# A change to a kernel

A Trainium2 kernel in raw Bass. Each change is traced through the code before it is run; then its result is given, and at the end why.

## The inputs

From the reference program:

~~~python
kernel_name = 'mk_perceiver_d1_seqx_r4_e59c96'
~~~

The reference program's inputs, by name, type and shape:

~~~text
x: float32 [2, 256, 256]
ctx_1024: float32 [2, 4096, 256]
itok_BxS_0_255: int32 [2, 256]
L0_xattn_Wqkv: float32 [4, 768, 256]
L0_xattn_bqkv: float32 [4, 768]
L0_xattn_Wo: float32 [4, 256, 256]
L0_xattn_bo: float32 [4, 256]
L0_xattn_Wq_c: float32 [4, 256, 256]
L0_xattn_Wkv_c: float32 [4, 512, 256]
L0_xattn_Wo_c: float32 [4, 256, 256]
L0_xattn_Wg: float32 [4, 1024, 256]
L0_xattn_Wu: float32 [4, 1024, 256]
L0_xattn_Wd: float32 [4, 256, 1024]
L0_xattn_n1: float32 [4, 256]
L0_xattn_n2: float32 [4, 256]
L0_xattn_n3: float32 [4, 256]
L0_xattn_nf: float32 [256]
L0_attn_wq: float32 [256, 256]
L0_attn_wkv: float32 [512, 256]
L0_attn_wo: float32 [256, 256]
L0_attn_gamma: float32 [256]
L0_attn_beta: float32 [256]
L0_ffn_w_gate: float32 [1024, 256]
L0_ffn_w_up: float32 [1024, 256]
L0_ffn_w_down: float32 [256, 1024]
~~~

## The kernel

This version passes the check below. Parts that the changes do not touch are left out, as marked.

~~~python
import math
from contextlib import ExitStack
import concourse.bass as bass
from concourse import mybir
F32 = mybir.dt.float32
F32R = mybir.dt.float32r
BF16 = mybir.dt.bfloat16
I32 = mybir.dt.int32
ALU = mybir.AluOpType
ACT = mybir.ActivationFunctionType
AX_X = mybir.AxisListType.X
P = 128
B, L, D = 2, 256, 256
H, HD = 16, 16
NL = 4
S_CTX = 4096
LOOKBACK = 128
F = 1024
QT = L // P
KT = D // P
HT = H // KT
FT = F // P
NBLK = S_CTX // P
RMS_EPS, LN_EPS = 1e-6, 1e-5
NEG = -1e30
NO_MAX = 3e38
MAGIC = 12582912.0
# ... lines 28 to 30 left out
WC_G, WC_U, WC_D, WC_N = 0, KT * F, 2 * KT * F, 2 * KT * F + FT * D
C_ID, C_CAUSAL, C_PAR, C_COS, C_SIN, C_IOTA, C_BAND = 0, 128, 256, 258, 290, 322, 450
C_HALF = 450 + QT * 128
# ... lines 34 to 36 left out
SG_H = 4
STRIP = 32
# ... lines 39 to 41 left out
RING = 3
ABS_CHUNKS = 4
NORMS = 3
GRP = [(q, r) for q in range(QT) for r in range(SG_H)]
# ... lines 46 to 51 stand in the diff
        return False, b, min(j, 1), (range(4), range(2), range(2, 4))[j]
    return True, (r - SELF_ROUNDS) // 2, None, range(2) if r % 2 == 0 else range(2, 4)
def cross_head(s, a):
    return 8 * (s % 2) + 2 * a + s // 2
def max_row(s):
    return (HD if s // 2 == 0 else 0) + s % 2
HIDDEN = [(b, f) for b in range(B) for f in range(FT)]
HIDDEN_BESIDE = [(0, 0), (1, FT - 1)]
HIDDEN_QUAD = [u for u in HIDDEN if u not in HIDDEN_BESIDE]
def perceiver(nc, x_in, ctx_in, seg_in, wa_in, wb_in, wc_in, nrm_in, bias_in, vec_in, wt_in, wf_in, const_in, out):
    stack = ExitStack()
    with stack:
        def sb(name, shape, dt=F32):
            return stack.enter_context(nc.sbuf_tensor(name, shape, dt))
        def ps(name, n):
            return stack.enter_context(nc.psum_tensor(name, [P, n], F32))
        def sem(name):
            return stack.enter_context(nc.semaphore(name))
        X0 = sb("X0", [P, 4, D])
        XE = sb("XE", [P, 4, D + 2])
        HE = sb("HE", [P, 4, D + 2])
        X, hs = XE[:, :, 0:D], HE[:, :, 0:D]
# ... lines 74 to 78 left out
        bias = sb("bias", [P, 4 * D])
        vec = bias[:, 0:3 * D]
        WT = WAB[:, 0:KT * 4 * D]
# ... lines 82 to 86 left out
        identB = sb("identB", [P, P], BF16)
        causB = sb("causB", [P, P], BF16)
# ... lines 89 to 109 left out
        XQ = [QO[:, b, :] for b in range(B)]
# ... lines 111 to 116 left out
        oT = [sb(f"oT{b}", [P, KT, L]) for b in range(B)]
# ... lines 118 to 143 left out
        bst = sb("bst", [P, 8, QT, 6])
        mv = sb("mv", [P, 8, QT, 2])
        lve = sb("lve", [P, 8, QT])
        lrs = sb("lrs", [P, 8, QT])
        ones = sb("ones", [P, P])
# ... lines 149 to 155 stand in the diff
        xq = XQ[0].bitcast(BF16).rearrange("p (t n) -> p t n", t=4)
        xqT = [XQ[1][:, b * 256:(b + 1) * 256].bitcast(BF16).rearrange("p (k n) -> p k n", k=KT) for b in range(B)]
        am = sb("am", [P, 4, 4])
        am2 = sb("am2", [P, 4, 4])
        sgu = sb("sgu", [P, 4, 3])
# ... lines 161 to 165 left out
        c_ld, seg_ld, vec_ld = sem("c_ld"), sem("seg_ld"), sem("vec_ld")
        x_ld = [sem(f"x_ld{b}") for b in range(B)]
        wa_ld, wb_ld, wc_ld, nrm_ld, bias_ld = sem("wa_ld"), sem("wb_ld"), sem("wc_ld"), sem("nrm_ld"), sem("bias_ld")
        wt_ld, wf_ld, ct_ld, g_ct_ld = sem("wt_ld"), sem("wf_ld"), sem("ct_ld"), sem("g_ct_ld")
        d_full = [sem(f"d_full{i}") for i in range(DBANKS)]
        d_free = [sem(f"d_free{i}") for i in range(DBANKS)]
        consts_set, pads_set, nb_set, seg_set = sem("consts_set"), sem("pads_set"), sem("nb_set"), sem("seg_set")
        ss_set, ms_set, rstd_set, h_set, x_set, x_kept = ([sem(f"{n}{b}") for b in range(B)] for n in ("ss_set", "ms_set", "rstd_set", "h_set", "x_set", "x_kept"))
        cos_set, sin_set, qr_set, xbo_set = ([sem(f"{n}{b}") for b in range(B)] for n in ("cos_set", "sin_set", "qr_set", "xbo_set"))
        s_full, s_max, t_full, t_exp, causal_set, rl_set = (
            sem(n) for n in ("s_full", "s_max", "t_full", "t_exp", "causal_set", "rl_set"))
        mask_cmp, mask_set = sem("mask_cmp"), sem("mask_set")
        wh_set, wl_set, hh_set, hx_set = (sem(n) for n in ("wh_set", "wl_set", "hh_set", "hx_set"))
        g_rel, g_cmp, g_mask, g_kv_full, g_kv_set, g_kt_full, g_kt_set = (
            sem(n) for n in ("g_rel", "g_cmp", "g_mask", "g_kv_full", "g_kv_set", "g_kt_full", "g_kt_set"))
        g_init, g_s_full, g_bmax, g_max, g_exp, g_t_full, g_t_copied, g_pv_done = (
            sem(n) for n in ("g_init", "g_s_full", "g_bmax", "g_max", "g_exp", "g_t_full", "g_t_copied", "g_pv_done"))
        g_dm, g_nmr, g_al, g_lr, g_lsum, g_scaled, g_added, g_rl, g_out = (
            sem(n) for n in ("g_dm", "g_nmr", "g_al", "g_lr", "g_lsum", "g_scaled", "g_added", "g_rl", "g_out"))
        sg_set, gu_full, hid_set = sem("sg_set"), sem("gu_full"), sem("hid_set")
        ln_var, ln_rstd, an_set, xn_set, beta_set, xq_set = ([sem(f"{n}{b}") for b in range(B)] for n in
            ("ln_var", "ln_rstd", "an_set", "xn_set", "beta_set", "xq_set"))
        x_part = [sem(f"x_part{b}") for b in range(B)]
        v_step, key_sin_set = sem("v_step"), sem("key_sin_set")
        qe_set = [sem(f"qe_set{b}") for b in range(B)]
        ws_full, sig_set, wpv_done, vz_set, band_set = sem("ws_full"), sem("sig_set"), sem("wpv_done"), sem("vz_set"), sem("band_set")
        qg_full, qg_free, qu_full, qu_free = sem("qg_full"), sem("qg_free"), sem("qu_full"), sem("qu_free")
        gq_scale_set, gq_scaled = sem("gq_scale_set"), sem("gq_scaled")
# ... lines 194 to 199 stand in the diff
        half = const[:, C_HALF:C_HALF + 2]
        row = const[:, C_ROW:C_ROW + 4]
        cos = const[:, C_COS:C_COS + QT * HD].rearrange("p (t d) -> p t d", t=QT)
        sin = const[:, C_SIN:C_SIN + QT * HD].rearrange("p (t d) -> p t d", t=QT)
# ... lines 204 to 210 left out
        Wd = WC[:, WC_D:WC_N].rearrange("p (k n) -> p k n", k=FT)
        Wt = WT.rearrange("p (w k n) -> p w k n", w=4, k=KT)
# ... lines 213 to 218 left out
        def next_bank(l, use):
            uses[l, use] = len(uses)
        def bank(l, use):
            return psD[uses[l, use] % DBANKS]
        def full(l, use):
            return d_full[uses[l, use] % DBANKS]
        def free(l, use):
            return d_free[uses[l, use] % DBANKS]
        def filled(l, use):
            return full(l, use), uses[l, use] // DBANKS + 1
        def free_for(l, use):
            return free(l, use), uses[l, use] // DBANKS + 1
        def emptied(l, use):
            return free(l, use), uses[l, use] // DBANKS + 2
# ... lines 233 to 246 left out
        def block_of(b, t, w, s):
            at = ((t * 2 + w) * H + SG_H * s) * STRIP
            return QKRF[b][:, at:at + P]
        def GU(t):
            return AQ[t // 2][:, (t % 2) * 2048:(t % 2) * 2048 + F]
        def GR(t):
            return AQ[t // 2][:, (t % 2) * 2048 + F:(t % 2) * 2048 + 2 * F]
        def GQ(t):
            return AT[t // 2][:, :, :].rearrange("p f n -> p (f n)").bitcast(BF16)[:, (t % 2) * 2048:(t % 2) * 2048 + F]
        def GQT(t):
            return AT[t // 2][:, :, :].rearrange("p f n -> p (f n)").bitcast(BF16)[:, (t % 2) * 2048 + F:(t % 2) * 2048 + 2 * F]
        block = stack.enter_context(nc.Block())
        @block.tensor
        def _(pe):
# ... lines 261 to 321 left out
            def scores(l, r):
# ... lines 323 to 350 left out
                for n, s in enumerate(ss):
                    for q in range(QT) if cross else (t,):
                        at, keys = ((2 * n + q) * P, P) if cross else (n * (t + 1) * P, (t + 1) * P)
# ... lines 354 to 370 left out
            def scores_T(l, r):
# ... lines 372 to 385 left out
                else:
                    for n, s in enumerate(ss):
                        for k in range(t + 1):
                            at = (n * (t + 1) + k) * P
# ... lines 390 to 393 left out
            def pv(l, r):
# ... lines 395 to 403 left out
                pe.wait_ge(*free_for(l, use))
# ... lines 405 to 410 left out
                else:
                    for k in range(t + 1):
                        for n, s in enumerate(ss):
                            at = (n * (t + 1) + k) * P
                            for a in range(4):
                                mm = pe.matmul(bank(l, use)[rows(a), n * P:(n + 1) * P], VA[b][:, k, SG_H * s + a, :],
                                               T[:, a, at:at + P], start=(at == 0), stop=True, skip_group_check=True)
                mm.then_inc(full(l, use), 1)
            def outputs_T(l, r):
# ... lines 420 to 422 left out
                next_bank(l, use)
                pe.wait_ge(*free_for(l, use))
                blocks = [2 * n + q for q in range(QT) for n in range(2)] if cross else range(len(ss))
                for n, m in enumerate(blocks):
                    mm = pe.transpose(bank(l, use)[:, n * P:(n + 1) * P], OA[:, m * P:(m + 1) * P], ident)
                mm.then_inc(full(l, use), 1)
# ... lines 429 to 431 left out
            def out_proj(l, b, use, W, source):
                next_bank(l, use)
                pe.wait_ge(*emptied(l, source))
                pe.wait_ge(*free_for(l, use))
# ... lines 436 to 441 stand in the diff
                use = f"qc{b}"
                next_bank(l, use)
                pe.wait_ge(*free_for(l, use))
                for m in range(KT):
                    mm = project(l, use, m * L, lambda k: Wqc[:, k, m * P:(m + 1) * P], lambda k: hT[b][:, k, :])
                mm.then_inc(full(l, use), 1)
            def cross_kv(l, b):
# ... lines 449 to 451 left out
                next_bank(l, use)
                pe.wait_ge(*free_for(l, use))
                project(l, use, 0, lambda k: CT[:, k, b, :], lambda k: Wkv[:, k, D:2 * D]).then_inc(full(l, use), 1)
            def cross_kT(l, b):
# ... lines 456 to 458 left out
                next_bank(l, use)
                pe.wait_ge(*free_for(l, use))
                for m in range(KT):
                    mm = project(l, use, m * P, lambda k: Wkv[:, k, m * P:(m + 1) * P], lambda k: CT[:, k, b, :], P)
                mm.then_inc(full(l, use), 1)
            def pick(i):
                return identB[:, rows(i)]
            def causal_strips():
                pe.wait_ge(consts_set, 1)
                next_bank(0, "mc")
                pe.wait_ge(*free_for(0, "mc"))
# ... lines 470 to 473 left out
                mm.then_inc(full(0, "mc"), 1)
            def query_mask_strips(i):
# ... lines 476 to 478 left out
                pe.wait_ge(*free_for(0, use))
# ... lines 480 to 482 left out
                mm.then_inc(full(0, use), 1)
# ... lines 484 to 503 left out
            def all_blocks(l, b):
                before = list(uses)[-DBANKS:]
                read = quad_reads(range(4))
                with pe.Fori(0, nb) as j:
# ... lines 508 to 524 left out
                    for i in range(NGRP + 2):
                        if i < NGRP:
# ... lines 527 to 530 left out
                            pe.matmul(S.rearrange("p (s k) -> p s k", s=4), identB[:, :],
                                      maskG[:, q, :].unsqueeze(1).broadcast_to([P, 4, P]), start=True, stop=False,
                                      skip_group_check=True)
                            for s in range(4):
                                mm = pe.matmul(S[:, s * P:(s + 1) * P], QKT[b][rows(r), s, q * P:(q + 1) * P],
                                               QKT[b][rows(r), s, L:L + P], start=False, stop=True,
                                               skip_group_check=True)
# ... lines 538 to 558 left out
            def gate_up(l, b, f):
# ... lines 560 to 563 left out
                if (b, f) in HIDDEN_BESIDE:
                    next_bank(l, f"gu{b}{f}")
                    pe.wait_ge(*free_for(l, f"gu{b}{f}"))
                    done = full(l, f"gu{b}{f}")
                else:
                    m = quad_hidden(l, b, f)
                    quad_free(hid_set, m + 1, [m % 4])
                    done = gu_full
# ... lines 572 to 637 left out
            def window_pv(b, r):
                use, n = f"pw{b}", b * WROUNDS + r
                if r == 0:
                    next_bank(NL, use)
                    pe.wait_ge(*free_for(NL, use))
# ... lines 643 to 646 left out
                for k in range(KT):
                    for e in range(2):
                        for q0, q1, _, j in WINDOW[r]:
                            at = (2 * k + e) * P + q0 % P
                            for a in range(4):
                                mm = pe.matmul(bank(NL, use)[rows(a), k * L + q0:k * L + q1],
                                               VP[b][:, j, e, k * P + a * STRIP:k * P + (a + 1) * STRIP],
                                               T[:, a, at:at + q1 - q0], start=(r == k == e == 0), stop=True,
                                               skip_group_check=True)
                mm.then_inc(wpv_done if r == 0 else full(NL, use), 1)
            def rounded_T(b):
                use = f"fn{b}"
                next_bank(NL, use)
                pe.wait_ge(xq_set[b], 2)
                pe.wait_ge(*free_for(NL, use))
                for k in range(KT):
                    for t in range(QT):
                        mm = pe.transpose(bank(NL, use)[:, :].bitcast(BF16)[:, k * L + t * P:k * L + (t + 1) * P],
                                          xq[:, 2 * b + t, k * P:(k + 1) * P], identB[:, :])
                mm.then_inc(full(NL, use), 1)
            def quantised_gate_up(t, j):
# ... lines 668 to 670 left out
                for w, ready in enumerate((qg_full, qu_full)):
                    Wx = WQ[w].rearrange("p (k n) -> p k n", k=KT)
                    for k in range(KT):
                        mm = pe.matmul(QB[j][w], xqT[t // 2][:, k, (t % 2) * P:(t % 2 + 1) * P],
                                       Wx[:, k, j * 512:(j + 1) * 512], start=(k == 0), stop=(k == KT - 1))
# ... lines 676 to 695 stand in the diff
                pe.wait_ge(asum_set, 3 * ABS_CHUNKS)
                pe.wait_ge(pool_set, 1)
                pe.wait_ge(*free_for(NL, "sum"))
                pe.matmul(bank(NL, "sum")[:, 0:3 * ABS_CHUNKS], ones[:, :], asum[:, :], start=True, stop=True)\
                  .then_inc(full(NL, "sum"), 1)
            def layer(l, further):
# ... lines 702 to 708 left out
                out_proj(l, 0, "wo0", Wo, "oT0")
# ... lines 710 to 889 left out
            def rest(further):
# ... lines 891 to 1044 left out
                down(NL - 1, 1, range(4, FT))
# ... lines 1046 to 1056 left out
                window_pv(0, 1)
                window_scores(1, 0)
                out_proj(NL, 0, "mwo0", Wt[:, 3, :, :], "pw0")
                window_scores(1, 1)
# ... lines 1061 to 1067 stand in the diff
                quantised_gate_up(1, 0)
                quantised_gate_up(1, 1)
# ... lines 1070 to 1083 stand in the diff
            with pe.If(nb < 1):
                rest(False)
            with pe.Else():
                uses.clear()
# ... lines 1088 to 1091 left out
        def _(sp):
            for b in range(B):
                sp.dma_start(X0[:, 2 * b:2 * b + 2, :], x_in[:, 2 * b:2 * b + 2, :]).then_inc(x_ld[b], 16)
# ... lines 1095 to 1097 left out
            sp.dma_start(bias[:, :], bias_in[0:1, :].broadcast_to([P, 4 * D])).then_inc(bias_ld, 16)
# ... lines 1099 to 1103 left out
            sp.wait_ge(*filled(0, "mq3"))
            sp.wait_ge(*filled(0, "mk3"))
# ... lines 1106 to 1113 left out
            for l in range(NL - 1):
# ... lines 1115 to 1118 left out
                sp.dma_start(bias[:, :], bias_in[l + 1:l + 2, :].broadcast_to([P, 4 * D])).then_inc(bias_ld, 16)
                sp.wait_ge(*filled(l, "wo1"))
# ... lines 1121 to 1123 left out
                sp.wait_ge(*filled(l, "cwo1"))
# ... lines 1125 to 1127 left out
                sp.wait_ge(*filled(l, "y1"))
# ... lines 1129 to 1143 left out
        def _(act):
            def squares(l, i, b):
                for t in range(QT):
# ... lines 1147 to 1150 left out
                    a = nc.scalar.activation(HE[:, 2 * b + t, 0:D + 1], XE[:, 2 * b + t, 0:D + 1], ACT.Square,
                                             scale=1.0 / math.sqrt(D), accum_out=ms[:, i * B + b, t:t + 1])
# ... lines 1153 to 1158 left out
            def key_strips(l, b):
                use = f"tk{b}"
                act.wait_ge(*filled(l, use))
                for s in range(4):
                    m = s % 2
                    a = nc.scalar.activation(QKT[b][:, s, L:L + P], bank(l, use)[:, m * P:(m + 1) * P], ACT.Identity,
                                             scale=half[:, s // 2:s // 2 + 1], bias=row[:, s:s + 1])
# ... lines 1166 to 1236 left out
            def band_strips(r):
                use = f"mw{r}"
                act.wait_ge(*filled(NL, use))
                nc.scalar.activation(maskQ[:, r, :], bank(NL, use)[:, :], ACT.Copy).then_inc(free(NL, use), 1)
# ... lines 1241 to 1244 left out
            def sum_abs(n):
                if n == 0:
                    act.wait_ge(wf_ld, 16)
                    act.wait_ge(hid_set, (NL - 1) * len(HIDDEN_QUAD))
                    act.wait_ge(*emptied(NL - 2, f"gu1{FT - 1}"))
                else:
                    act.wait_ge(asum_set, n)
                w, at = n // ABS_CHUNKS, n % ABS_CHUNKS * 512
                nc.scalar.activation(SG[:, :, :].rearrange("p a n -> p (a n)"), WF[:, w, at:at + 512],
                                     ACT.Abs, accum_out=asum[:, n:n + 1]).then_inc(asum_set, 1)
            def window_q(b):
                act.wait_ge(*filled(NL, f"wq{b}"))
# ... lines 1257 to 1259 left out
                a.then_inc(free(NL, f"wq{b}"), 1)
            def window_v(b):
                act.wait_ge(vz_set, 1)
                act.wait_ge(*filled(NL, f"wv{b}"))
                for e in range(2):
                    at = slice(e * HD, (e + 1) * HD)
                    a = nc.scalar.activation(VP[b][:, 0:2, e, :].rearrange("p j (g c) -> p j g c", c=STRIP)[:, :, :, at],
                                             bank(NL, f"wv{b}")[:, :].rearrange("p (j g c) -> p j g c", j=2, c=STRIP)[:, :, :, at],
                                             ACT.Copy)
                a.then_inc(free(NL, f"wv{b}"), 1)
            def sigmoid_table():
                nc.scalar.activation(warm[:, :], mhalf[:, 0:1], ACT.Sigmoid)
            def sigmoids(n):
# ... lines 1273 to 1275 left out
                elif n == 3:
                    act.wait_ge(*filled(NL, "pw0"))
                nc.scalar.activation(PTR[:, n % 2, :], QD[:, :], ACT.Sigmoid).then_inc(sig_set, 1)
            def ternary(n):
                w, at, size = (n, 0, 2048) if n < 2 else (2, (n - 2) * 1024, 1024)
                act.wait_ge(tern_step, w + 1)
                if n == 0:
                    act.wait_ge(*filled(NL - 1, "cwo1"))
                if n == 2:
                    act.wait_ge(wl_set, NL * B * FT)
# ... lines 1286 to 1297 stand in the diff
                self_strips(l, 1, 1, 0)
                strip_outputs(l, 2)
                copy_oT(l, 0, "oT0")
                query_max_strips(l, 3)
# ... lines 1302 to 1439 left out
            def rest(further):
# ... lines 1441 to 1596 left out
                ternary(1)
# ... lines 1598 to 1600 left out
                sigmoids(3)
                window_v(1)
                ternary(2)
                copy_oT(NL, 1, "pw1")
# ... lines 1605 to 1621 stand in the diff
                rest(True)
        @block.vector
        def _(dve):
            steps = [0]
            def done(ins):
                steps[0] += 1
                ins.then_inc(v_step, 1)
                dve.wait_ge(v_step, steps[0])
            def first_mean_square(b):
                dve.wait_ge(ln_var[b], 1)
                done(dve.reciprocal(ms[:, b, :], lve[:, b, :]))
                done(dve.tensor_tensor(ms[:, b, :], ms[:, b, :], mv[:, b, :, 1], ALU.mult))
                dve.tensor_scalar(ms[:, b, :], ms[:, b, :], RMS_EPS, None, ALU.add).then_inc(ms_set[b], 1)
            def normalise(l, i, b):
                dve.wait_ge(rstd_set[b], l * NORMS + i + 1)
                for t in range(QT):
                    dve.tensor_scalar(hs[:, 2 * b + t, :], X[:, 2 * b + t, :], rstd[:, i * B + b, t:t + 1], None,
                                      ALU.mult).then_inc(h_set[b], 1)
            def weigh_T(l, i, b):
                use = f"n{i}{b}"
                dve.wait_ge(nrm_ld, l * 16 + 16)
                dve.wait_ge(*filled(l, use))
                for k in range(KT):
                    v = dve.tensor_scalar(hT[b][:, k, :], bank(l, use)[:, k * L:(k + 1) * L],
                                          nrm[:, i * KT + k:i * KT + k + 1], None, ALU.mult)
                v.then_inc(free(l, use), 1)
            def biased_qk(l, b, t):
# ... lines 1649 to 1651 left out
                dve.wait_ge(*filled(l, use))
                dve.scalar_tensor_tensor(QK[b][:, t, :], bank(l, use)[:, :], (rstd if l else rs0)[:, b, t:t + 1], bias[:, 0:2 * D], ALU.mult, ALU.add)\
                   .then_inc(free(l, use), 1)
            def biased_v(l, b):
# ... lines 1656 to 1658 left out
                dve.wait_ge(*filled(l, use))
# ... lines 1660 to 1663 left out
                v.then_inc(free(l, use), 1)
# ... lines 1665 to 1670 left out
            def key_sines(b, t):
                half = HD // 2
# ... lines 1673 to 1687 left out
            def maxima(l, r):
# ... lines 1689 to 1691 left out
                if cross:
                    at = max_row(ss[0])
# ... lines 1694 to 1802 left out
            def layernorm_stats(n, b, src):
                if n < B:
                    dve.wait_ge(x_ld[b], 16)
                for t in range(QT):
                    v = dve.bn_stats(bst[:, n, t, :], src[:, 2 * b + t, :])
                done(v)
                for t in range(QT):
                    v = dve.bn_aggr(mv[:, n, t, :], bst[:, n, t, :])
                done(v)
                dve.tensor_scalar(lve[:, n, :], mv[:, n, :, 1], LN_EPS, None, ALU.add).then_inc(ln_var[b], 1)
            def layernorm_apply(n, b, src, dst, last):
                dve.wait_ge(ln_rstd[b], n // B + 1)
                for t in range(QT):
                    v = dve.tensor_scalar(dst[:, 2 * b + t, :], src[:, 2 * b + t, :], mv[:, n, t, 0:1],
                                          lrs[:, n, t:t + 1], ALU.subtract, ALU.mult)
                last(v)
            def centre(b):
                for t in range(QT):
                    v = dve.tensor_scalar(hs[:, 2 * b + t, :], X0[:, 2 * b + t, :], mv[:, b, t, 0:1], None, ALU.subtract)
                v.then_inc(x_set[b], 1)
            def first_scale(b):
                dve.wait_ge(ln_rstd[b], 1)
# ... lines 1825 to 1829 left out
            def quantise_scales(t, n, src, which):
                a = (am, am2)[which]
                done(dve.tensor_reduce(a[:, t:t + n, 0], src, AX_X, ALU.max, apply_absolute_value=True))
                done(dve.tensor_scalar(a[:, t:t + n, 3], a[:, t:t + n, 0], 1e-5, 1.0 / 127.0, ALU.max, ALU.mult))
                done(dve.reciprocal(a[:, t:t + n, 2], a[:, t:t + n, 3]))
            def add_layers(b):
# ... lines 1836 to 1840 left out
                done(v)
            def window_T(b):
                dve.wait_ge(*filled(NL, f"an{b}"))
                dve.tensor_copy(hT[b][:, :, :].rearrange("p k n -> p (k n)"), bank(NL, f"an{b}")[:, :])\
                   .then_inc(free(NL, f"an{b}"), 1)
            def window_k(b):
                dve.wait_ge(*filled(NL, f"wk{b}"))
                dve.tensor_copy(kTs[b][:, :, :].rearrange("p k n -> p (k n)"), bank(NL, f"wk{b}")[:, :])\
                   .then_inc(free(NL, f"wk{b}"), 1)
            def window_middle_v(b):
                dve.wait_ge(vz_set, 1)
                dve.wait_ge(*filled(NL, f"wm{b}"))
                for e in range(2):
                    at = slice(e * HD, (e + 1) * HD)
                    v = dve.tensor_copy(VP[b][:, 2, e, :].rearrange("p (g c) -> p g c", c=STRIP)[:, :, at],
                                        bank(NL, f"wm{b}")[:, 0:D].rearrange("p (g c) -> p g c", c=STRIP)[:, :, at])
                v.then_inc(free(NL, f"wm{b}"), 1)
            def window_sum(b):
                use = f"mwo{b}"
                dve.wait_ge(*filled(NL, use))
                dve.tensor_tensor(X[:, 2 * b:2 * b + 2, :], hs[:, 2 * b:2 * b + 2, :], tiles(bank(NL, use)[:, :]), ALU.add)\
                   .then_inc(free(NL, use), 1)
                dve.wait_ge(*emptied(NL, use))
            def window_gamma(b):
                for t in range(QT):
# ... lines 1866 to 1871 stand in the diff
                for t in range(QT):
                    v = dve.scalar_tensor_tensor(X0[:, 2 * b + t, :], hs[:, 2 * b + t, :], lrs[:, 4 + b, t:t + 1],
                                                 X0[:, 2 * b + t, :], ALU.mult, ALU.add)
                done(v)
            def round_tokens(b):
                ts = (2 * b, 2 * b + 1)
                quantise_scales(b * 2, 2, hs[:, 2 * b:2 * b + 2, :], 0)
                for t in ts:
                    v = dve.tensor_scalar(hs[:, t, :], hs[:, t, :], am[:, t, 2:3], MAGIC, ALU.mult, ALU.add)
# ... lines 1881 to 1895 stand in the diff
                                         sgu[:, t, 1:2], GR(t)[:, j * 512:(j + 1) * 512], ALU.mult, ALU.mult)\
# ... lines 1897 to 1913 stand in the diff
            def means():
                dve.wait_ge(*filled(NL, "sum"))
                dve.tensor_reduce(awsum[:, :], bank(NL, "sum")[:, 0:3 * ABS_CHUNKS].rearrange("p (w c) -> p w c", w=3), AX_X,
# ... lines 1917 to 1922 stand in the diff
                dve.tensor_copy(bandB[:, :, :], band).then_inc(band_set, 1)
                dve.wait_ge(mask_cmp, 1)
                dve.tensor_tensor(maskB[:, :, :], mA0, mB0, ALU.add).then_inc(mask_set, 1)
            def layer(l, further):
# ... lines 1927 to 2090 left out
            def rest(further):
# ... lines 2092 to 2253 left out
                layernorm_stats(2, 0, X0)
# ... lines 2255 to 2257 left out
                layernorm_apply(2, 0, X0, hs, lambda v: v.then_inc(an_set[0], 1))
# ... lines 2259 to 2264 left out
                layernorm_stats(3, 1, X0)
                layernorm_apply(3, 1, X0, hs, lambda v: v.then_inc(an_set[1], 1))
# ... lines 2267 to 2270 left out
                window_sum(0)
                layernorm_stats(4, 0, X)
                window_gamma(0)
                window_residual(0)
# ... lines 2275 to 2310 stand in the diff
            steps_so_far = steps[0]
            with dve.If(nb < 1):
                rest(False)
            with dve.Else():
                steps[0] = steps_so_far
                rest(True)
        @block.gpsimd
        def _(pool):
# ... lines 2319 to 2324 stand in the diff
            pool.wait_ge(pool_set, 1)
            def rsqrt(l, i, b):
                if l == i == 0:
                    pool.wait_ge(ms_set[b], 1)
# ... lines 2329 to 2332 left out
            def ln_rsqrt(n):
                pool.wait_ge(ln_var[n % B], n // B + 1)
                nc.gpsimd.tensor_tensor(lrs[:, n, :], lve[:, n, :], mhalf[:, :], ALU.pow).then_inc(ln_rstd[n % B], 1)
# ... lines 2336 to 2345 left out
            def sines(l, b, t):
                half = HD // 2
# ... lines 2348 to 2355 left out
            def add_bo(l, b):
                if l == 0:
                    pool.wait_ge(x_kept[b], 1)
                else:
                    pool.wait_ge(*filled(l, f"n0{b}"))
                    pool.wait_ge(ss_set[b], l * NORMS)
                pool.wait_ge(bias_ld, l * 16 + 16)
                x = X[:, 2 * b:2 * b + 2, :]
                nc.gpsimd.tensor_tensor(x, x, bias[:, 3 * D:4 * D].unsqueeze(1).broadcast_to([P, QT, D]), ALU.add)\
# ... lines 2365 to 2371 left out
            def weigh_last(b):
                pool.wait_ge(vec_ld, 16)
                pool.wait_ge(*emptied(NL - 1, f"y{b}"))
                nc.gpsimd.tensor_tensor(On[b][:, :, :], X[:, 2 * b:2 * b + 2, :], vec[:, 0:D].unsqueeze(1).broadcast_to([P, QT, D]),
                                        ALU.mult).then_inc(xn_set[b], 1)
            def add_beta(b):
                pool.wait_ge(an_set[b], 1)
# ... lines 2379 to 2389 stand in the diff
                    pool.wait_ge(mw_set, 1)
                nc.gpsimd.tensor_scalar(WF[:, w, :], WF[:, w, :], rw[:, w:w + 1], MAGIC, ALU.mult, ALU.add).then_inc(tern_step, 1)
            def all_blocks(l, b):
                pool.wait_ge(*emptied(l, "ot7" if b == 0 else "ot9"))
                nc.gpsimd.tensor_tensor(segR[:, :], segF[:, :], ones[:, 0:4], ALU.mult).then_inc(g_rel, 1)
                pool.wait_ge(g_rel, 2 * (l * B + b) * (nb + 1) + 1)
                nc.gpsimd.tensor_tensor(segL[:, :], segR[:, :], look[:, :], ALU.subtract).then_inc(g_rel, 1)
# ... lines 2397 to 2399 left out
                with pool.Fori(0, nb) as j:
# ... lines 2401 to 2403 left out
                    nc.gpsimd.tensor_tensor(segR[:, :], segR[:, :], step[:, :], ALU.subtract).then_inc(g_rel, 1)
                    nc.gpsimd.tensor_tensor(segL[:, :], segL[:, :], step[:, :], ALU.subtract).then_inc(g_rel, 1)
                    pool.wait_ge(g_max, (c + 1) * NGRP)
                    nc.gpsimd.tensor_tensor(dm[:, :], nmN[:, :], nmR[:, :], ALU.subtract).then_inc(g_dm, 1)
                    pool.wait_ge(g_dm, c + 1)
                    nc.gpsimd.tensor_tensor(nmR[:, :], nmN[:, :], ones[:, 0:QT * H], ALU.mult).then_inc(g_nmr, 1)
                    pool.wait_ge(g_al, c + 1)
                    nc.gpsimd.tensor_tensor(lR[:, :], lR[:, :], al[:, :], ALU.mult).then_inc(g_lr, 1)
                    pool.wait_ge(g_lr, c + 1)
                    pool.wait_ge(g_exp, (c + 1) * NGRP)
                    nc.gpsimd.tensor_tensor(lR[:, :], lR[:, :], lB[:, :], ALU.add).then_inc(g_lsum, 1)
# ... lines 2415 to 2459 left out
            def rest(further):
# ... lines 2461 to 2504 left out
                rsqrt(NL, 0, 1)
                ln_rsqrt(3)
                add_beta(1)
                ln_rsqrt(4)
# ... lines 2509 to 2514 stand in the diff
                rest(True)
def constants():
    import numpy as np
    c = np.zeros((P, C_N), np.float32)
# ... lines 2519 to 2533 left out
    for r, parts in enumerate(WINDOW):
        for q0, q1, k0, _ in parts:
            back = np.arange(q0, q1)[None, :] - (k0 + p[:, None])
            at = C_BAND + r * P + q0 % P
            c[:, at:at + q1 - q0] = np.where((back >= 1) & (back <= HD), 0.0, NEG)
# ... lines 2539 to 2545 left out
def kernel(**inputs):
# ... lines 2547 to 2550 left out
    X, A, G = "L0_xattn_", "L0_attn_", "L0_ffn_"
# ... lines 2552 to 2559 left out
    bias = np.concatenate([a[X + "bqkv"], a[X + "bo"]], -1)
    vec = np.concatenate([a[X + "nf"], a[A + "gamma"], a[A + "beta"]])[None, :]
# ... lines 2562 to 2573 left out
~~~

## The check

Each version is built for the chip and then run in the instruction-level simulator with its race detector on. The run must end, and the outputs must be finite and agree with the reference within bounds. A version can fail by a data race, a semaphore race, a deadlock, NaN or inf, wrong values, a read of memory that it has not written, or a refusal by the build. The simulator fills memory that was never written with NaN and refuses most reads of bytes that still belong to an earlier tile.

## Change 1, to the kernel above

~~~diff
--- before.py
+++ after.py
@@ -46,6 +46,7 @@
 NGRP = len(GRP)
 WINDOW = [[(0, 128, 0, 0)], [(128, 144, 64, 2), (144, 256, 128, 1)]]
 WROUNDS = len(WINDOW)
+LAST = 3
 def round_of(r):
     if r < SELF_ROUNDS:
         b, j = r // 3, r % 3
@@ -149,7 +150,10 @@
         asum = sb("asum", [P, 3 * ABS_CHUNKS])
         awsum = sb("awsum", [P, 3])
         negmagic = sb("negmagic", [P, 1])
+        c127 = sb("c127", [P, 1])
         mw = sb("mw", [P, 3])
+        nmw = sb("nmw", [P, 1])
+        minus = causB
         rw = sb("rw", [P, 3])
         WQ = ([WAB[:, (2 + w) * 1024:(3 + w) * 1024].bitcast(BF16) for w in range(2)]
               + [WC[:, 0:1024].bitcast(BF16)])
@@ -194,6 +198,8 @@
         asum_set, mw_set, tern_set, sgu_set = sem("asum_set"), sem("mw_set"), sem("tern_set"), sem("sgu_set")
         pool_set, tern_step = sem("pool_set"), sem("tern_step")
         gq_set = sem("gq_set")
+        cen_set, tok_scale_set, tok_scaled, hidden_sgu_set = sem("cen_set"), sem("tok_scale_set"), sem("tok_scaled"), sem("hidden_sgu_set")
+        last_scaled, last_set, last_T, last_bounded, minus_set = sem("last_scaled"), sem("last_set"), sem("last_T"), sem("last_bounded"), sem("minus_set")
         stored = sem("stored")
         ident = const[:, C_ID:C_ID + P]
         parity = const[:, C_PAR:C_PAR + 2]
@@ -436,6 +442,20 @@
                 for t in range(QT):
                     mm = project(l, use, t * D, lambda k: oT[b][:, k, t * P:(t + 1) * P], lambda k: W[:, k, :])
                 mm.then_inc(full(l, use), 1)
+            def out_proj_on_tokens(b, source):
+                use = f"mwo{b}"
+                next_bank(NL, use)
+                pe.wait_ge(an_set[b], 1)
+                pe.wait_ge(*free_for(NL, use))
+                for t in range(QT):
+                    pe.matmul(bank(NL, use)[:, t * D:(t + 1) * D], ident, hs[:, 2 * b + t, :], start=(t == 0), stop=False,
+                              skip_group_check=True)
+                pe.wait_ge(*emptied(NL, source))
+                for t in range(QT):
+                    for k in range(KT):
+                        mm = pe.matmul(bank(NL, use)[:, t * D:(t + 1) * D], oT[b][:, k, t * P:(t + 1) * P], Wt[:, 3, k, :],
+                                       start=False, stop=(k == KT - 1), skip_group_check=True)
+                mm.then_inc(full(NL, use), 1)
             def cross_q(l, b):
                 pe.wait_ge(*emptied(l, f"n1{b}"))
                 pe.wait_ge(wb_ld, l * 16 + 16)
@@ -676,20 +696,33 @@
                     mm.then_inc(ready, 1)
             def hidden_T(t):
                 next_bank(NL, f"gT{t}")
-                pe.wait_ge(gq_set, t + 1)
                 pe.wait_ge(*free_for(NL, f"gT{t}"))
+                if t < LAST:
+                    pe.wait_ge(gq_set, t + 1)
                 for f in range(FT):
+                    if t == LAST and f % (FT // 2) == 0:
+                        pe.wait_ge(last_set, f // (FT // 2) + 1)
                     mm = pe.transpose(bank(NL, f"gT{t}")[:, :].bitcast(BF16)[:, f * P:(f + 1) * P],
                                       GQ(t)[:, f * P:(f + 1) * P], identB[:, :])
+                    if t == LAST and f == FT // 2 - 1:
+                        mm.then_inc(last_T, 1)
                 mm.then_inc(full(NL, f"gT{t}"), 1)
             def quantised_down(t):
                 next_bank(NL, f"d{t}")
                 pe.wait_ge(tern_set, 4)
-                pe.wait_ge(*emptied(NL, f"gT{t}"))
                 pe.wait_ge(*free_for(NL, f"d{t}"))
+                if t < LAST:
+                    pe.wait_ge(minus_set, 1)
+                    for f in range(FT):
+                        pe.matmul(bank(NL, f"d{t}")[:, 0:D], minus[:, :], WQ[2][:, f * D:(f + 1) * D], start=(f == 0), stop=False)
+                    pe.wait_ge(*emptied(NL, f"gT{t}"))
                 for f in range(FT):
+                    if t == LAST and f == 0:
+                        pe.wait_ge(last_bounded, 1)
+                    if t == LAST and f == FT // 2:
+                        pe.wait_ge(*emptied(NL, f"gT{t}"))
                     mm = pe.matmul(bank(NL, f"d{t}")[:, 0:D], GQT(t)[:, f * P:(f + 1) * P],
-                                   WQ[2][:, f * D:(f + 1) * D], start=(f == 0), stop=(f == FT - 1))
+                                   WQ[2][:, f * D:(f + 1) * D], start=(t == LAST and f == 0), stop=(f == FT - 1))
                 mm.then_inc(full(NL, f"d{t}"), 1)
             def sums():
                 next_bank(NL, "sum")
@@ -1061,7 +1094,7 @@
                 window_v(1)
                 window_pv(1, 0)
                 window_pv(1, 1)
-                out_proj(NL, 1, "mwo1", Wt[:, 3, :, :], "pw1")
+                out_proj_on_tokens(1, "pw1")
                 rounded_T(0)
                 quantised_gate_up(0, 0)
                 quantised_gate_up(0, 1)
@@ -1070,14 +1103,14 @@
                 rounded_T(1)
                 quantised_gate_up(2, 0)
                 quantised_gate_up(2, 1)
+                hidden_T(0)
                 quantised_gate_up(3, 0)
                 quantised_gate_up(3, 1)
-                hidden_T(0)
                 hidden_T(1)
                 quantised_down(0)
                 hidden_T(2)
+                hidden_T(3)
                 quantised_down(1)
-                hidden_T(3)
                 quantised_down(2)
                 quantised_down(3)
             uses_so_far, quad_so_far = dict(uses), list(quad_use)
@@ -1286,12 +1319,31 @@
                 nc.scalar.activation(WQ[w][:, at:at + size], WF[:, w, at:at + size], ACT.Sign, bias=negmagic[:, :])\
                   .then_inc(tern_set, 1)
             def quantised_gates(t, j):
-                act.wait_ge(sgu_set, t // 2 * 2 + 2)
+                act.wait_ge(sgu_set, t // 2 + 1)
                 act.wait_ge(qg_full, 2 * t + j + 1)
                 nc.scalar.activation(GR(t)[:, j * 512:(j + 1) * 512], QB[j][0], ACT.Silu, scale=sgu[:, t, 0:1]).then_inc(qg_free, 1)
             def scale_hidden(t):
                 act.wait_ge(gq_scale_set, t + 1)
                 nc.scalar.activation(GU(t), GU(t), ACT.Copy, scale=am2[:, t, 2:3], bias=MAGIC).then_inc(gq_scaled, 1)
+            def scale_last_hidden():
+                act.wait_ge(gq_scale_set, LAST + 1)
+                nc.scalar.activation(GU(LAST)[:, F // 2:F], GU(LAST)[:, F // 2:F], ACT.Copy, scale=am2[:, LAST, 2:3], bias=MAGIC)\
+                  .then_inc(last_scaled, 1)
+            def hidden_T(t):
+                act.wait_ge(*filled(NL, f"gT{t}"))
+                nc.scalar.activation(GQT(t), bank(NL, f"gT{t}")[:, :].bitcast(BF16), ACT.Relu, scale=-1.0, bias=c127[:, :])\
+                  .then_inc(free(NL, f"gT{t}"), 1)
+            def centre(b):
+                act.wait_ge(ln_var[b], 4)
+                for t in range(QT):
+                    a = nc.scalar.activation(hs[:, 2 * b + t, :], X0[:, 2 * b + t, :], ACT.Identity, scale=-1.0,
+                                             bias=mv[:, 6 + b, t, 0:1])
+                a.then_inc(cen_set, 1)
+            def scale_tokens(b):
+                act.wait_ge(tok_scale_set, 1)
+                for t in range(QT):
+                    a = nc.scalar.activation(hs[:, 2 * b + t, :], hs[:, 2 * b + t, :], ACT.Copy, scale=am[:, 2 * b + t, 1:2], bias=MAGIC)
+                a.then_inc(tok_scaled, 1)
             def layer(l, further):
                 self_strips(l, 1, 0, 1)
                 strip_outputs(l, 1)
@@ -1605,17 +1657,22 @@
                 silu_table()
                 quantised_gates(0, 0)
                 quantised_gates(0, 1)
+                centre(1)
                 quantised_gates(1, 0)
+                scale_tokens(1)
                 quantised_gates(1, 1)
+                scale_hidden(0)
+                ternary(3)
                 quantised_gates(2, 0)
                 quantised_gates(2, 1)
+                scale_hidden(1)
                 quantised_gates(3, 0)
-                scale_hidden(0)
-                ternary(3)
-                scale_hidden(1)
+                hidden_T(0)
                 quantised_gates(3, 1)
                 scale_hidden(2)
-                scale_hidden(3)
+                hidden_T(1)
+                scale_last_hidden()
+                hidden_T(2)
             with act.If(nb < 1):
                 rest(False)
             with act.Else():
@@ -1866,6 +1923,23 @@
                     v = dve.scalar_tensor_tensor(hs[:, 2 * b + t, :], X[:, 2 * b + t, :], mv[:, 4 + b, t, 0:1],
                                                  vec[:, D:2 * D], ALU.subtract, ALU.mult)
                 done(v)
+            def window_sum_stats(b):
+                use, n = f"mwo{b}", 4 + b
+                dve.wait_ge(*filled(NL, use))
+                for t in range(QT):
+                    v = dve.bn_stats(bst[:, n, t, :], bank(NL, use)[:, t * D:(t + 1) * D])
+                done(v)
+                for t in range(QT):
+                    v = dve.bn_aggr(mv[:, n, t, :], bst[:, n, t, :])
+                done(v)
+                dve.tensor_scalar(lve[:, n, :], mv[:, n, :, 1], LN_EPS, None, ALU.add).then_inc(ln_var[b], 1)
+            def window_sum_gamma(b):
+                use = f"mwo{b}"
+                for t in range(QT):
+                    v = dve.scalar_tensor_tensor(hs[:, 2 * b + t, :], bank(NL, use)[:, t * D:(t + 1) * D], mv[:, 4 + b, t, 0:1],
+                                                 vec[:, D:2 * D], ALU.subtract, ALU.mult)
+                v.then_inc(free(NL, use), 1)
+                dve.wait_ge(*emptied(NL, use))
             def window_residual(b):
                 dve.wait_ge(beta_set[b], 1)
                 dve.wait_ge(ln_rstd[b], 3)
@@ -1881,15 +1955,30 @@
                 done(v)
                 for t in ts:
                     dve.tensor_scalar(xq[:, t, :], hs[:, t, :], MAGIC, 127.0, ALU.subtract, ALU.min).then_inc(xq_set[b], 1)
-                for w in range(2):
-                    dve.tensor_scalar(sgu[:, 2 * b:2 * b + 2, w], am[:, 2 * b:2 * b + 2, 3], mw[:, w:w + 1], None, ALU.mult)\
-                       .then_inc(sgu_set, 1)
+                token_sgu(b)
+            def token_sgu(b):
+                dve.tensor_tensor(sgu[:, 2 * b:2 * b + 2, 0:2], am[:, 2 * b:2 * b + 2, 3].unsqueeze(2).broadcast_to([P, 2, 2]),
+                                  mw[:, 0:2].unsqueeze(1).broadcast_to([P, 2, 2]), ALU.mult).then_inc(sgu_set, 1)
+            def centred_scales(b):
+                ts = slice(2 * b, 2 * b + 2)
+                dve.wait_ge(cen_set, 1)
+                done(dve.tensor_reduce(am[:, ts, 0], hs[:, ts, :], AX_X, ALU.max, apply_absolute_value=True))
+                dve.wait_ge(ln_rstd[b], 4)
+                done(dve.tensor_tensor(am[:, ts, 0], am[:, ts, 0], lrs[:, 6 + b, :], ALU.mult))
+                done(dve.tensor_scalar(am[:, ts, 3], am[:, ts, 0], 1e-5, 1.0 / 127.0, ALU.max, ALU.mult))
+                done(dve.reciprocal(am[:, ts, 2], am[:, ts, 3]))
+                dve.scalar_tensor_tensor(am[:, ts, 1], am[:, ts, 2], -1.0, lrs[:, 6 + b, :], ALU.mult, ALU.mult).then_inc(tok_scale_set, 1)
+                token_sgu(b)
+            def round_centred(b):
+                dve.wait_ge(tok_scaled, 1)
+                for t in (2 * b, 2 * b + 1):
+                    dve.tensor_scalar(xq[:, t, :], hs[:, t, :], MAGIC, 127.0, ALU.subtract, ALU.min).then_inc(xq_set[b], 1)
             def rounded_T(b):
                 dve.wait_ge(*filled(NL, f"fn{b}"))
                 dve.tensor_scalar(xqT[b][:, :, :].rearrange("p k n -> p (k n)"), bank(NL, f"fn{b}")[:, :].bitcast(BF16)[:, 0:KT * L],
                                   -128.0, None, ALU.max).then_inc(free(NL, f"fn{b}"), 1)
             def quantised_hidden(t, j):
-                dve.wait_ge(sgu_set, t // 2 * 2 + 2)
+                dve.wait_ge(sgu_set, t // 2 + 1)
                 dve.wait_ge(qu_full, 2 * t + j + 1)
                 dve.wait_ge(qg_free, 2 * t + j + 1)
                 dve.scalar_tensor_tensor(GU(t)[:, j * 512:(j + 1) * 512], QB[j][1],
@@ -1897,17 +1986,28 @@
                    .then_inc(qu_free, 1)
             def hidden_scales(t):
                 dve.wait_ge(qu_free, 2 * t + 2)
-                quantise_scales(t, 1, GU(t).unsqueeze(1), 1)
-                dve.tensor_scalar(sgu[:, t, 2:3], am2[:, t, 3:4], mw[:, 2:3], None, ALU.mult).then_inc(gq_scale_set, 1)
+                done(dve.tensor_reduce(am2[:, t:t + 1, 0], GU(t).unsqueeze(1), AX_X, ALU.max, apply_absolute_value=True))
+                done(dve.tensor_scalar(am2[:, t:t + 1, 3], am2[:, t:t + 1, 0], 1e-5, 1.0 / 127.0, ALU.max, ALU.mult))
+                dve.reciprocal(am2[:, t:t + 1, 2], am2[:, t:t + 1, 3]).then_inc(gq_scale_set, 1)
             def round_hidden(t):
                 dve.wait_ge(gq_scaled, t + 1)
-                dve.tensor_scalar(GQ(t), GU(t), MAGIC, 127.0, ALU.subtract, ALU.min).then_inc(gq_set, 1)
-            def hidden_T(t):
-                dve.wait_ge(*filled(NL, f"gT{t}"))
-                dve.tensor_scalar(GQT(t), bank(NL, f"gT{t}")[:, :].bitcast(BF16), -128.0, None, ALU.max)\
-                   .then_inc(free(NL, f"gT{t}"), 1)
+                dve.tensor_scalar(GQ(t), GU(t), MAGIC, -128.0, ALU.subtract, ALU.max).then_inc(gq_set, 1)
+            def scale_last_hidden():
+                dve.wait_ge(gq_scale_set, LAST + 1)
+                done(dve.tensor_scalar(GU(LAST)[:, 0:F // 2], GU(LAST)[:, 0:F // 2], am2[:, LAST, 2:3], MAGIC, ALU.mult, ALU.add))
+            def round_last_hidden(half):
+                if half:
+                    dve.wait_ge(last_scaled, 1)
+                at = slice(half * F // 2, (half + 1) * F // 2)
+                dve.tensor_scalar(GQ(LAST)[:, at], GU(LAST)[:, at], MAGIC, 127.0, ALU.subtract, ALU.min).then_inc(last_set, 1)
+            def last_hidden_T(half):
+                use = f"gT{LAST}"
+                dve.wait_ge(*(filled(NL, use) if half else (last_T, 1)))
+                at = slice(half * F // 2, (half + 1) * F // 2)
+                dve.tensor_scalar(GQT(LAST)[:, at], bank(NL, use)[:, :].bitcast(BF16)[:, at], -128.0, None, ALU.max)\
+                   .then_inc(*((free(NL, use), 1) if half else (last_bounded, 1)))
             def output(t):
-                dve.wait_ge(gq_scale_set, t + 1)
+                dve.wait_ge(hidden_sgu_set, t + 1)
                 dve.wait_ge(*filled(NL, f"d{t}"))
                 dve.scalar_tensor_tensor(X[:, t, :], bank(NL, f"d{t}")[:, 0:D], sgu[:, t, 2:3], X0[:, t, :],
                                          ALU.mult, ALU.add).then_inc(free(NL, f"d{t}"), 1)
@@ -1917,6 +2017,7 @@
                                   ALU.add).then_inc(free(NL, "sum"), 1)
                 dve.wait_ge(*emptied(NL, "sum"))
                 done(dve.tensor_scalar(mw[:, :], awsum[:, :], 1.0 / (F * D), 1e-5, ALU.mult, ALU.max))
+                dve.tensor_scalar(nmw[:, :], mw[:, 2:3], -1.0, None, ALU.mult)
                 dve.reciprocal(rw[:, :], mw[:, :]).then_inc(mw_set, 1)
             def masks():
                 compare(0, 4, segL, segF, mA0, mB0).then_inc(mask_cmp, 1)
@@ -2275,36 +2376,35 @@
                 layernorm_stats(6, 0, X0)
                 layernorm_apply(6, 0, X0, hs, done)
                 round_tokens(0)
-                window_sum(1)
-                layernorm_stats(5, 1, X)
+                window_sum_stats(1)
                 rounded_T(0)
-                window_gamma(1)
+                window_sum_gamma(1)
                 window_residual(1)
                 layernorm_stats(7, 1, X0)
                 quantised_hidden(0, 0)
                 quantised_hidden(0, 1)
-                layernorm_apply(7, 1, X0, hs, done)
-                round_tokens(1)
+                centred_scales(1)
+                hidden_scales(0)
+                round_centred(1)
                 quantised_hidden(1, 0)
+                rounded_T(1)
                 quantised_hidden(1, 1)
-                rounded_T(1)
-                hidden_scales(0)
+                hidden_scales(1)
+                round_hidden(0)
                 quantised_hidden(2, 0)
-                hidden_scales(1)
                 quantised_hidden(2, 1)
+                hidden_scales(2)
+                round_hidden(1)
                 quantised_hidden(3, 0)
-                hidden_scales(2)
-                round_hidden(0)
-                round_hidden(1)
                 quantised_hidden(3, 1)
-                hidden_T(0)
                 hidden_scales(3)
+                scale_last_hidden()
+                round_last_hidden(0)
                 round_hidden(2)
-                hidden_T(1)
+                round_last_hidden(1)
                 output(0)
-                round_hidden(3)
-                hidden_T(2)
-                hidden_T(3)
+                last_hidden_T(0)
+                last_hidden_T(1)
                 output(1)
                 output(2)
                 output(3)
@@ -2319,6 +2419,7 @@
             pool.memset(mhalf[:, :], -0.5)
             pool.memset(XE[:, :, D:D + 1], math.sqrt(RMS_EPS * D))
             pool.memset(negmagic[:, :], -MAGIC)
+            pool.memset(c127[:, :], 127.0)
             pool.memset(step[:, :], float(P))
             pool.memset(look[:, :], float(LOOKBACK))
             pool.memset(ones[:, :], 1.0).then_inc(pool_set, 1)
@@ -2379,11 +2480,16 @@
                 x = X0[:, 2 * b:2 * b + 2, :]
                 nc.gpsimd.tensor_tensor(x, x, vec[:, 2 * D:3 * D].unsqueeze(1).broadcast_to([P, QT, D]), ALU.add)\
                     .then_inc(beta_set[b], 1)
+            def hidden_sgu(t):
+                pool.wait_ge(gq_scale_set, t + 1)
+                nc.gpsimd.tensor_tensor(sgu[:, t, 2:3], am2[:, t, 3:4], nmw[:, :] if t < LAST else mw[:, 2:3], ALU.mult)\
+                    .then_inc(hidden_sgu_set, 1)
             def value_pads():
                 pool.wait_ge(*filled(NL - 1, "cwo1"))
                 for b in range(B):
                     g = pool.memset(VPF[b], 0.0)
                 g.then_inc(vz_set, 1)
+                pool.memset(minus[:, :], -127.0).then_inc(minus_set, 1)
             def scale_ternary(w):
                 if w == 0:
                     pool.wait_ge(wf_ld, 16)
@@ -2509,6 +2615,8 @@
                 ln_rsqrt(6)
                 ln_rsqrt(5)
                 ln_rsqrt(7)
+                for t in range(4):
+                    hidden_sgu(t)
             with pool.If(nb < 1):
                 rest(False)
             with pool.Else():
~~~

### Trace

1. The diff in its order.
- Adds `LAST = 3`, tiles `c127`, `nmw` ([P,1]), alias `minus = causB`, and nine semaphores.
- PE: `out_proj_on_tokens` (bank mwo1, hs, oT, Wt); `hidden_T` and `quantised_down` split for t == 3, with `minus` matmuls for t < 3; new call order.
- ACT: `sgu_set` threshold; `scale_last_hidden`, `hidden_T`, `centre`, `scale_tokens`; new order.
- DVE: `window_sum_stats`/`window_sum_gamma` (PSUM source), `token_sgu`, `centred_scales`, `round_centred`, split last token tile, `nmw`, new order.
- Pool: `c127`, `hidden_sgu`, memset of `minus`.

2. Token projection. `start=(t == 0)` on the first identity matmul clears the bank's bits. The t=1 identity matmul has start=False and finds clear bits on columns 256..511, so it overwrites. The oT products then add. The Trainium skill's PSUM page gives this as the valid idiom. hs for b=1 is covered by `an_set[1]`, and oT by `emptied(NL, "pw1")`. DVE overwrites hs only in `window_sum_gamma`, after `filled(mwo1)`. Each DVE instruction there has one PSUM tensor input. The bank is released on the second gamma instruction and `emptied` is waited for, so residual reads finished hs.

3. Centred tokens. `centre(1)` waits `ln_var[1]` at 4: stats n=1,3,5,7 give exactly four. It computes mean - X0 with `mv[:, 7]`. The abs maximum is unchanged by sign, then is multiplied by lrs. `am[...,1]` = -(1/s)·lrs, so hs·am1 + MAGIC is the normalised value over s. The ACT read-after-write on hs goes through `cen_set`, DVE, `tok_scale_set`. The column `am[...,1]` is written before `tok_scale_set` fires. Values agree.

4. `sgu_set`: `token_sgu(0)` gives 1, `token_sgu(1)` gives 2; waits are t//2+1 = 1,1,2,2. Column 2 is written by Pool alone, and `output` waits `hidden_sgu_set` at t+1. `nmw` is written before the reciprocal that raises `mw_set`; Pool waited for `mw_set` in `scale_ternary`. Those are closed by their waits.

5. Sign trick. For t < 3, GQ = max(x, -128), and GQT = Relu(127 - x), range 0..255, exact in bf16. The `minus` matmuls contribute -127·sum W; the total is -x·W. `nmw` is -mw, giving the right sign. The `minus` f=0 matmul starts the group, and the second loop has start false for t < 3. For t = 3, start is true at f=0 and `mw` is positive. `c127` is set before the `pool_set` increment, beside `negmagic`.

6. Does the memset of `minus` destroy a live causal mask? Pool has waited for `filled(NL - 1, "cwo1")`, after the last layer's self attention on PE. The printed window code uses bandB and `maskQ`. PE waits `minus_set`. No reader of causB after that point is printed.

7. Bank order: mwo1, fn0, fn1, gT0, gT1, d0, gT2, gT3, d1, d2, d3. DBANKS is left out. With four banks, gT3 needs gT0 free (ACT `hidden_T(0)`), d1 needs gT1, d2 needs d0 (`output(0)`), d3 needs gT2 (ACT `hidden_T(2)`). With three, gT3 needs gT1, d1 needs d0, d2 needs gT2 and d3 needs gT3. All are reached.

8. Is there a cycle? First trips: ACT gates(0,0),(0,1), centre; DVE has finished stats 7. `tok_scale_set` comes before DVE waits for `tok_scaled`; ACT gates(1,0) needs only QB slot 0, freed by `quantised_hidden(0,0)`. Middle: PE `hidden_T(0)` needs `gq_set` 1, raised before `quantised_hidden(2,0)`; ACT gates(3,0) follows it. End: PE `hidden_T(3)` needs `last_set` 1 and 2, raised before `output(0)`; ACT `scale_last_hidden` needs gT1 filled, earlier on PE. d0 precedes it on PE. No cycle.

9. Last tile's writes. DVE scales GU(3)[0:512] and waits with `done`; ACT scales [512:1024] and raises `last_scaled`. `round_last_hidden(0)` and `(1)` raise `last_set` to 1 and 2. GQ(2)'s `gq_set` is 3. Halves are disjoint.

10. Last tile's transposes. PE writes f=0..3 into bytes 0..1023 of bank gT3 and raises `last_T`. It then waits `last_set` 2 and writes f=4..7 into bytes 1024..2047 of the same 2 KiB bank, on all 128 partitions. DVE does `output(0)`, then `last_hidden_T(0)`, whose wait is `(last_T, 1)`, and reads bytes 0..1023. Can this read meet the later transposes? `last_set` 2 was raised by DVE before `output(0)`, so PE is released at that moment; nothing makes DVE wait until f=7 has completed. `output(0)` waits for d0, issued on PE before hidden_T(2), so it does not cover f=4..7 of gT3. Only the second half waits `filled(NL, use)`.

11. The bytes are disjoint, but the Trainium skill's PSUM page states that a TensorE write and a VectorE read in one bank and quadrant at once collide, even at disjoint columns, and asks for semaphore guarding by bank × quadrant. `output(0)` gives some delay, roughly that of the four transposes, but a delay is not an order. Thus an unordered pair stands on one bank.

12. Remaining last-tile places. PE f=0..3 of d3 wait `last_bounded`, f=4..7 wait `emptied(gT3)`. GQT(3) halves are disjoint. ACT's read of gT2 is in another bank. The added space is a few bytes per partition.

13. Weighing: arithmetic, thresholds and queue order hold. The one fault found is the unordered DVE read of bank gT3 beside PE's transposes f=4..7. It depends on the detector treating a bank as the unit, or on the two meeting in time. The forecast is a PSUM bank conflict, with real doubt because the bytes do not overlap.

Verdict before the run: it fails with a data race (chance of passing: 42 in 100).

### Result

The version failed with a data race.

~~~text
PsumBankConflict: PSUM bank conflict (core 0): DVE READ(psD0) and the earlier PE WRITE(psD0) both use PSUM bank 4, partitions 0-31, and nothing orders them: the earlier instruction is PE instruction #4519 and engine DVE is only synchronized with PE instructions through #4515.
Prior Instruction I-5796 :  PE Matmult out=[dt.bfloat16@psD0_set+896:[[1024, 128], [1, 128]]] in=[dt.bfloat16@identB_set:[[128, 128], [1, 128]], dt.bfloat16@HID1_set+2944:[[4096, 128], [1, 128]]] start_tensor_calc=True stop_tensor_calc=True is_transpose=True tile_size=(128, 128) tile_position=(0, 0)  update:S[d_full0]++1
Current Instruction I-16145 : DVE TensorScalarPtr wait:S[last_T]>=1 out=[dt.bfloat16@HID1_set+3072:[[4096, 128], [1, 512]]] in=[dt.bfloat16@psD0_set:[[1024, 128], [1, 512]], -128] op0=AluOpType.max reverse0=False op1=AluOpType.bypass reverse1=False apply_transpose=False is_tensor_scalar_addr=False is_scalar_tensor_tensor=False is_tensor_tensor_scan=False negate_second_output=False  update:S[last_bounded]++1
~~~

## Trying a fix

Steps 10 and 11 found this: PE #4519 is the f=7 transpose (`psD0_set+896`), #4515 is f=3 with `last_T`, and DVE I-16145 is `last_hidden_T(0)`, all in bank 4. Its read needs `filled(NL, use)`, because disjoint columns do not separate a bank.

~~~diff
--- before.py
+++ after.py
@@ -200,5 +200,5 @@
         gq_set = sem("gq_set")
         cen_set, tok_scale_set, tok_scaled, hidden_sgu_set = sem("cen_set"), sem("tok_scale_set"), sem("tok_scaled"), sem("hidden_sgu_set")
-        last_scaled, last_set, last_T, last_bounded, minus_set = sem("last_scaled"), sem("last_set"), sem("last_T"), sem("last_bounded"), sem("minus_set")
+        last_scaled, last_set, last_bounded, minus_set = sem("last_scaled"), sem("last_set"), sem("last_bounded"), sem("minus_set")
         stored = sem("stored")
         ident = const[:, C_ID:C_ID + P]
@@ -705,6 +705,4 @@
                     mm = pe.transpose(bank(NL, f"gT{t}")[:, :].bitcast(BF16)[:, f * P:(f + 1) * P],
                                       GQ(t)[:, f * P:(f + 1) * P], identB[:, :])
-                    if t == LAST and f == FT // 2 - 1:
-                        mm.then_inc(last_T, 1)
                 mm.then_inc(full(NL, f"gT{t}"), 1)
             def quantised_down(t):
@@ -2003,5 +2001,5 @@
             def last_hidden_T(half):
                 use = f"gT{LAST}"
-                dve.wait_ge(*(filled(NL, use) if half else (last_T, 1)))
+                dve.wait_ge(*filled(NL, use))
                 at = slice(half * F // 2, (half + 1) * F // 2)
                 dve.tensor_scalar(GQT(LAST)[:, at], bank(NL, use)[:, :].bitcast(BF16)[:, at], -128.0, None, ALU.max)\
~~~

Both DVE reads of gT3 now follow f=7, so no PE write to that bank is open beside them. The new wait cannot close a cycle: PE needs `last_set` at 2, which `round_last_hidden(1)` raises before the read, and the bank's release. `last_bounded` still lets the first matmuls of d3 start before the second half is bounded. The remaining risk is a later fault that this conflict hid. Chance of passing: 88 in 100.

The patched version passed the check.

The pass confirms that ordering the first half's read after the whole bank fill removes the reported conflict and leaves no second fault for this check; the patched version was not run on a chip. It cures the fault but gives up bounding the first half during transposes f=4..7. Giving each half its own bank would be another place to mend. The forecast's claim of no cycle partly rested on the left-out `DBANKS`.

## Why change 1 failed

The rule comes from the Trainium skill's PSUM page: a TensorE write and a VectorE read must be ordered by bank × quadrant, disjoint columns included. Before the change, DVE's `hidden_T` waited for `filled(NL, f"gT{t}")`, so its read followed all eight transposes.

A chip could meet this fault too: the page measured `PSUM_COLLISION` and wrong read data when such accesses overlap. Whether they overlap in time here is not known.

The trace in hindsight. The forecast of the trace was right. Steps 10 and 11 decided it and hold, apart from step 11's "roughly that of the four transposes", which is a guess.

Step 8 is false at "needs only QB slot 0": `quantised_gates(1, 0)` waits for `sgu_set` 1 and `qg_full` 3, and the PE's slot wait is left out.

Steps 6 and 7 rested partly on left-out lines, the readers of `causB` and `DBANKS`; the patched version's pass shows no fault there. The failing result settles step 13's doubt: between two engines in PSUM the detector works by bank and partitions, not by bytes.

To carry over. When a change lets a Vector read begin on half of a PSUM bank while TensorE still fills the other half, check that a semaphore orders the read against every write to that bank and quadrant, not only those to the bytes read. The same holds for any two of TensorE, ScalarE and VectorE that use one bank and quadrant.
